# A change to a kernel

A Trainium2 kernel in raw Bass. Each change is traced through the code before it is run; then its result is given, and at the end why.

## The inputs

From the reference program:

~~~python
kernel_name = 'mk_gnn_preln_d4_gnn_r16_031f81'
~~~

The reference program's inputs, by name, type and shape:

~~~text
x: float32 [6250, 128]
src: int32 [100000]
dst: int32 [100000]
edge_attr_128: float32 [100000, 128]
L0_gnn_w1: float32 [128, 128]
L0_gnn_b1: float32 [128]
L0_gnn_w2: float32 [128, 128]
L0_gnn_b2: float32 [128]
L1_gnn_Wq: float32 [128, 128]
L1_gnn_bq: float32 [128]
L1_gnn_Wk: float32 [128, 128]
L1_gnn_bk: float32 [128]
L1_gnn_Wv: float32 [128, 128]
L1_gnn_bv: float32 [128]
L1_gnn_We: float32 [128, 128]
L1_gnn_Wskip: float32 [128, 128]
L1_gnn_bskip: float32 [128]
L1_gnn_Wbeta: float32 [384, 1]
L1_gnn_ln_gamma: float32 [128]
L1_gnn_ln_beta: float32 [128]
L2_gnn_W_neigh1: float32 [128, 128]
L2_gnn_b_neigh1: float32 [128]
L2_gnn_W_self1: float32 [128, 128]
L2_gnn_b_self1: float32 [128]
L2_gnn_W_neigh2: float32 [128, 128]
L2_gnn_b_neigh2: float32 [128]
L2_gnn_W_self2: float32 [128, 128]
L2_gnn_b_self2: float32 [128]
L3_gnn_W_src: float32 [128, 128]
L3_gnn_b_src: float32 [128]
L3_gnn_W_dst: float32 [128, 128]
L3_gnn_b_dst: float32 [128]
L3_gnn_W_edge: float32 [256, 128]
L3_gnn_b_edge: float32 [128]
L3_gnn_W_gate: float32 [384, 3]
L3_gnn_b_gate: float32 [3]
~~~

## The kernel

This version passes the check below. Parts that the changes do not touch are left out, as marked.

~~~python
import numpy as np
import concourse.bass as bass
from concourse import mybir
from contextlib import ExitStack, contextmanager
P = 128
NODES, EDGES, D = 6250, 100000, 128
HEADS = 8
HEAD_DIM = D // HEADS
BLOCKS = -(-NODES // P)
TAIL = NODES - (BLOCKS - 1) * P
TILES = -(-EDGES // P)
STEPS_MAX = TILES + BLOCKS - 1
# ... lines 13 to 18 left out
PAIRS = -(-TILES // 2)
# ... lines 20 to 25 left out
VBLOCKS = -(-(NODES + PAIRS + 1) // P)
VSTEPS = VBLOCKS + BLOCKS - 1
# ... lines 28 to 45 left out
GROUP = 7
GROUPS = BLOCKS // GROUP
# ... lines 48 to 64 left out
EPS = 1e-5
# ... lines 66 to 76 left out
BIASES = """L0_b2 L1_bq L1_bk L1_bv L1_bskip L1_gamma L1_beta L1_Wbeta_out L1_Wbeta_skip
# ... lines 78 to 82 left out
def edge_loop(engine, stages, turns=TURNS):
# ... lines 84 to 96 left out
def pair_loop(engine, count, step):
    with engine.Fori(0, count // 2) as i:
        for s in range(2):
            step(i * 2 + s, s)
    for n in range(count // 2 * 2, count):
        step(n, n % 2)
class Chain:
    def __init__(self, engine, sem):
        self.engine, self.sem, self.count, self.turn = engine, sem, 0, None
    def after(self, instruction):
        instruction.then_inc(self.sem, 1)
        self.count += 1
        self.engine.wait_ge(self.sem, self.count if self.turn is None else self.turn + self.count)
# ... lines 110 to 118 left out
def program(nc, a, out):
    F32, I32, BF16 = mybir.dt.float32, mybir.dt.int32, mybir.dt.bfloat16
    ALU, ACT, AX = mybir.AluOpType, mybir.ActivationFunctionType, mybir.AxisListType
    PE, DVE, SP, ACTIVATION = (mybir.EngineType.PE, mybir.EngineType.DVE, mybir.EngineType.SP,
                               mybir.EngineType.Activation)
    ds = bass.ds
    with ExitStack() as ctx:
# ... lines 126 to 154 left out
        acc_flat = sb("acc", [P, BLOCKS * ATT_W])
        def by_block(flat, n=BLOCKS, width=D):
            return flat[:, 0:n * width].rearrange("p (b f) -> p b f", f=width)
        x, h, t, w, acc = (by_block(v) for v in (x_flat, h_flat, t_flat, w_flat, acc_flat))
        stat = sb("stat", [P, 8, BLOCKS])
        dinv, half_dinv, half_dinv2, inv_deg, root_deg = (
# ... lines 161 to 189 left out
        w_logit = sb("w_logit", [P, 8])
# ... lines 191 to 222 left out
        halves = part(attr_t_flat, 0, (BLOCKS, 6))
# ... lines 224 to 243 left out
        before = sb("before", [P, CHUNKS], I32)
# ... lines 245 to 303 left out
        ps = ctx.enter_context(nc.psum_tensor("ps", [P, 8 * BANK], F32))
# ... lines 305 to 308 left out
        def sem(name):
            if name not in sems:
                sems[name] = ctx.enter_context(nc.semaphore(name))
            return sems[name]
# ... lines 313 to 322 left out
        def weight(name):
            return weights_once[:, WEIGHTS_ONCE.index(name), :] if name in WEIGHTS_ONCE else weights[:, WEIGHTS.index(name), :]
# ... lines 325 to 423 left out
        def pairs_dve(dve, chain):
# ... lines 425 to 452 left out
            nc.vector.tensor_tensor(v_begun, v_tops.unsqueeze(1).broadcast_to((P, PAIR_CHUNKS, VBLOCKS)),
                                    pair_small[:, 5, :].unsqueeze(2).broadcast_to((P, PAIR_CHUNKS, VBLOCKS)), ALU.is_ge).then_inc(sem("asked"), 1)
# ... lines 455 to 563 left out
        def node_ends_dve(dve, chain, deg):
# ... lines 565 to 567 left out
            chain.after(nc.vector.scalar_tensor_tensor(node_v[:, 0, :], rows_i[:, 0, :], 1.0, rows_i[:, 1, :], ALU.add, ALU.subtract))
# ... lines 569 to 573 left out
            chain.after(nc.vector.tensor_tensor(node_v[:, 2, :], node_v[:, 2, :], node_v[:, 1, :], ALU.subtract))
# ... lines 575 to 595 left out
        def v_steps_dve(dve, chain):
# ... lines 597 to 607 left out
            nc.vector.scalar_tensor_tensor(col(V_COUNT), col(V_LAST), 1.0, col(V_FIRST), ALU.add, ALU.subtract).then_inc(sem("asked"), 1)
            dve.wait_ge(sem("answered"), ANSWERED.index("v_summed") + 1)
            chain.after(nc.vector.tensor_tensor(col(V_START), banks(4)[:, 2 * BLOCKS:2 * BLOCKS + 1], col(V_COUNT), ALU.subtract))
            nc.vector.tensor_tensor(col(V_LEAD), col(V_FIRST), col(V_START), ALU.subtract).then_inc(sem("asked"), 1)
# ... lines 612 to 614 left out
            chain.after(nc.vector.tensor_tensor(v_diff[:, 1:VBLOCKS], v_wide[:, 1, 1:VBLOCKS], v_wide[:, 1, 0:VBLOCKS - 1], ALU.subtract))
            chain.after(nc.vector.tensor_scalar(v_junk[:, 0:VBLOCKS], v_wide[:, 0, 0:VBLOCKS], number, None, ALU.is_le, ALU.add, accum_out=col(V_NO)))
            chain.after(nc.vector.scalar_tensor_tensor(v_junk[:, P:P + VBLOCKS], v_wide[:, 0, 0:VBLOCKS], number, v_diff[:, 0:VBLOCKS],
# ... lines 618 to 621 left out
            nos, its_block = banks(3)[:, 2 * P:2 * P + VSTEPS], banks(3)[:, 3 * P:3 * P + VSTEPS]
# ... lines 623 to 628 left out
            with chain.loop(VSTEPS // U, 1) as i:
# ... lines 630 to 634 left out
            chain.after(nc.vector.scalar_tensor_tensor(rel_v, rel_v, -1.0, v_bad, ALU.add, ALU.subtract))
# ... lines 636 to 644 left out
        HALVES = 2 * VBLOCKS
# ... lines 646 to 648 left out
        assert 2 * (VBLOCKS - 1 - LATER_V) + PAIR_STEPS + 2 == VSTEPS and BEHIND % 2 == 0
# ... lines 650 to 665 left out
        def split_act(act, j, source):
            def high(g):
                act.wait_ge(sem("source_ready"), j * GROUPS + g + 1)
                nc.scalar.activation(group(xs, g)[:, :, 0:D], group(source, g), ACT.Copy).then_inc(sem("high_ready"), 1)
            def middle(g):
                act.wait_ge(sem("left_ready"), j * GROUPS + g + 1)
                nc.scalar.activation(group(xs, g)[:, :, D:2 * D], group(left_over, g), ACT.Copy).then_inc(sem("middle_ready"), 1)
            for g in range(GROUPS + 1):
                if g < GROUPS:
                    high(g)
                if g >= 1:
                    middle(g - 1)
        def split_dve(dve, j, source, make):
            def left(g):
                dve.wait_ge(sem("high_ready"), j * GROUPS + g + 1)
                nc.vector.tensor_tensor(group(left_over, g), group(source, g), group(xs, g)[:, :, 0:D], ALU.subtract).then_inc(sem("left_ready"), 1)
            def low(g):
                dve.wait_ge(sem("middle_ready"), j * GROUPS + g + 1)
                dve.wait_ge(sem("left_ready"), j * GROUPS + g + 1)
                nc.vector.tensor_tensor(group(xs, g)[:, :, 2 * D:SPLIT], group(left_over, g), group(xs, g)[:, :, D:2 * D],
                                        ALU.subtract).then_inc(sem("xs_ready"), 1)
# ... lines 687 to 693 left out
        def dense_pe(pe, j):
            def multiply(v, s, turn, first=False):
                wait(pe, sem("y_ready"), j * VBLOCKS + v - 1)
                at = banks(s)[:, 0:SPLIT]
                for hf in range(2):
                    pe.wait_ge(adj_in[2 * s + hf], 16 * (turn + j * (VBLOCKS // 2) + 1))
# ... lines 700 to 705 left out
            def combine(s, n, block):
                pe.wait_ge(sem("hot_v_ready"), j * VSTEPS + s + 1)
                if not isinstance(s, int) or s >= STEP_RING:
                    pe.wait_ge(sem("sum_added"), s + (j * VSTEPS - STEP_RING + 1))
                nc.tensor.matmul(combined(n), hot_v[:, n % STEP_RING, :], one(y, block), start=True, stop=True).then_inc(sem("summed"), 1)
            def combine_pair(v, first, n, blocks):
                pe.wait_ge(sem("y_ready"), v + j * VBLOCKS)
                for e in range(PAIR_STEPS):
                    combine(first + e, n + e, blocks[e])
            blocks = registers(PE, v_row, 0, PAIR_STEPS * (PEELED - LATER_V), VBLOCKS - 1)
# ... lines 716 to 719 left out
            with pe.Fori(PEELED // 2, VBLOCKS // 2) as i:
                blocks = registers(PE, v_row, i * 4 - 2 * LATER_V, 2 * PAIR_STEPS, VBLOCKS - 1)
                for s in range(2):
                    multiply(i * 2 + s, s, i)
# ... lines 724 to 738 stand in the diff
                dve.wait_ge(sem("y_high"), j * VBLOCKS + v + 1)
                dve.sem_inc(sem("turn"), 1)
                nc.vector.tensor_tensor(one(y, v), one(y, v), banks(s)[:, D:2 * D], ALU.add).then_inc(sem("y_middle"), 1)
                dve.wait_ge(sem("y_middle"), j * VBLOCKS + v + 1)
                dve.sem_inc(sem("turn"), 1)
                nc.vector.tensor_tensor(one(y, v), one(y, v), banks(s)[:, 2 * D:SPLIT], ALU.add).then_inc(sem("y_ready"), 1)
            def make_hots(first, n):
                for e in range(PAIR_STEPS):
                    nc.vector.tensor_tensor(hot_v[:, (n + e) % STEP_RING, :], iota[:], rel_v[:, ds(first + e, 1)].broadcast_to((P, P)),
                                            ALU.is_equal).then_inc(sem("hot_v_ready"), 1)
            def add_pair(first, n, blocks):
                for e in range(PAIR_STEPS):
                    dve.wait_ge(sem("summed"), j * VSTEPS + first + (e + 1))
                    wait(dve, sem("sum_added"), j * VSTEPS + first + e)
                    nc.vector.tensor_tensor(one(acc, blocks[e]), one(acc, blocks[e]), combined(n + e), ALU.add).then_inc(sem("sum_added"), 1)
            for v in range(LATER_V):
                take(v, v % 2)
            make_hots(0, 0)
            blocks = registers(DVE, b_row, 0, PAIR_STEPS, BLOCKS - 1)
            take(LATER_V, LATER_V % 2)
            make_hots(PAIR_STEPS, PAIR_STEPS)
            add_pair(0, 0, blocks)
            def turn(i, behind=lambda v: None):
                blocks = registers(DVE, b_row, i * 4 - 2 * LATER_V, 2 * PAIR_STEPS, BLOCKS - 1)
                for s in range(2):
                    take(i * 2 + s, s)
                    add_pair(i * 4 + (2 * s - 2 * LATER_V), 2 * s - 2 * LATER_V, blocks[2 * s:])
                    make_hots(i * 4 + (2 * s - 2 * LATER_V + PAIR_STEPS), 2 * s - 2 * LATER_V + PAIR_STEPS)
                    behind(i * 2 + s)
            def complete_at(v):
                dve.wait_ge(sem("sum_added"), j * VSTEPS + 2 * (v - LATER_V) + PAIR_STEPS)
                complete(v - EARLY_FROM)
            turns = (VBLOCKS if complete is None else EARLY_FROM) // 2
            with dve.Fori((LATER_V + 1) // 2, turns) as i:
                turn(i)
            for i in range(turns, VBLOCKS // 2):
                turn(i, complete_at)
            blocks = registers(DVE, b_row, VSTEPS - PAIR_STEPS, PAIR_STEPS, BLOCKS - 1)
            add_pair(VSTEPS - PAIR_STEPS, VSTEPS - PAIR_STEPS, blocks)
            dve.wait_ge(sem("sum_added"), (j + 1) * VSTEPS)
        def group(v, g):
            return v[:, ds(g * GROUP, GROUP), :]
        def group_nodes(v, g):
            return v[:, ds(g * GROUP, GROUP)].unsqueeze(2).broadcast_to((P, GROUP, D))
        LEFT_RING = 3
        left_ring = [part(work, (2 + k) * GROUP * D, (GROUP, D)) for k in range(LEFT_RING)]
        def split_products_act(act, j, products, ahead=lambda g: None):
            def high(g):
                nc.scalar.activation(group(xs, g)[:, :, 0:D], products.output(act, g, 0), ACT.Copy).then_inc(sem("high_ready"), 1)
            def middle(g):
                act.wait_ge(sem("left_ready"), j * GROUPS + g + 1)
                nc.scalar.activation(group(xs, g)[:, :, D:2 * D], left_ring[g % LEFT_RING], ACT.Copy).then_inc(sem("middle_ready"), 1)
# ... lines 791 to 793 left out
            for g in range(GROUPS):
# ... lines 795 to 798 left out
                high(g)
# ... lines 800 to 802 left out
        def split_products_dve(dve, j, products):
            def left(g):
                dve.wait_ge(sem("high_ready"), j * GROUPS + g + 1)
                nc.vector.tensor_tensor(left_ring[g % LEFT_RING], products.output(dve, g, 0), group(xs, g)[:, :, 0:D],
                                        ALU.subtract).then_inc(sem("left_ready"), 1)
                dve.wait_ge(sem("left_ready"), j * GROUPS + g + 1)
                dve.sem_inc(sem("g_used"), 1)
            def low(g):
                dve.wait_ge(sem("middle_ready"), j * GROUPS + g + 1)
                nc.vector.tensor_tensor(group(xs, g)[:, :, 2 * D:SPLIT], left_ring[g % LEFT_RING], group(xs, g)[:, :, D:2 * D],
                                        ALU.subtract).then_inc(sem("xs_ready"), 1)
# ... lines 814 to 819 left out
        class Products:
            all = []
            def __init__(self, event, source, outputs, function=ACT.Copy, turned=lambda g: stage_t[g % 2]):
                self.event, self.source, self.outputs, self.function, self.turned = event, source, outputs, function, turned
                self.src0 = GROUPS * sum(p.event is not None for p in self.all)
# ... lines 825 to 830 left out
            def copy(self, act, g):
                act.wait_ge(sem("g_t"), self.src0 + g + 1)
                nc.scalar.activation(self.turned(g), banks(0, 2)[:, 0:GROUP * P].rearrange("p (b f) -> p b f", f=P),
                                     self.function).then_inc(sem("g_t_copied"), 1)
            def act(self, act, ahead=lambda g: None):
                ahead(0)
                ahead(1)
                for g in range(GROUPS):
                    self.copy(act, g)
                    if g + 2 < GROUPS:
                        ahead(g + 2)
            def pe(self, pe, sums=0):
                def turn(g):
                    pe.wait_ge(sem(self.event), g + 1)
                    wait(pe, sem("g_t_copied"), self.src0 + g)
                    for j in range(GROUP):
                        last = nc.tensor.transpose(banks(0, 2)[:, j * P:(j + 1) * P], self.source[:, g * GROUP + j, :], ident[:])
                    last.then_inc(sem("g_t"), 1)
                def multiply(g):
                    pe.wait_ge(sem("g_t_copied"), self.src0 + (g + 1 if self.event is not None else 0))
                    for o, (matrix, columns, _) in enumerate(self.outputs):
                        wait(pe, sem("g_used"), self.out0 + max(self.number(g, o) - OUT_SETS + 1, 0))
                        pe.sem_inc(sem("turn"), 1)
                        for j in range(GROUP):
                            last = nc.tensor.matmul(self.place(g, o)[:, j, 0:columns], self.turned(g)[:, j, :], matrix, start=True, stop=True)
                        last.then_inc(sem("g_out"), 1)
                if self.event is None:
                    for g in range(GROUPS):
                        multiply(g)
                    return
                turn(0)
                for g in range(GROUPS):
                    if g + 1 < GROUPS:
                        turn(g + 1)
                    if g == 0:
                        wait(pe, sem("sum_added"), sums)
                    multiply(g)
# ... lines 868 to 879 left out
        def with_bias(target, name):
            return lambda g, src: nc.vector.tensor_tensor(group(target, g), src, bias(name, GROUP), ALU.add)
        def onto(target):
            return lambda g, src: nc.vector.tensor_tensor(group(target, g), group(target, g), src, ALU.add)
        def onto_scaled(target, source, by, g):
            for j in range(GROUP):
                b = g * GROUP + j
# ... lines 887 to 893 stand in the diff
            wide = b_logit[:].unsqueeze(1).broadcast_to((P, GROUP, 8))
            nc.vector.tensor_tensor(group(logits_src, g), src[:, :, 0:4], wide[:, :, 0:4], ALU.add)
            return nc.vector.tensor_tensor(group(logits_dst, g), src[:, :, 4:8], wide[:, :, 4:8], ALU.add)
        def take_skip(g, src):
            return nc.vector.tensor_scalar(stat[:, 6, ds(g * GROUP, GROUP)], src[:, :, 0], b_skip_beta[:], None, ALU.add)
        p_l0 = Products("l0_ready", acc, [(weight("L0_w1"), D, take_l0)], ACT.Relu)
        p_qkv = Products("qkv_ready", h, [(weight("L1_Wk"), D, with_bias(acc, "L1_bk")), (weight("L1_Wv"), D, with_bias(w, "L1_bv"))],
                         turned=lambda g: group(t, g))
        p_q = Products(None, h, [(weight("L1_Wskip"), D, with_bias(h, "L1_bskip")), (w_skip_beta[:], 1, take_skip),
# ... lines 903 to 923 stand in the diff
                b = g * GROUP + j
# ... lines 925 to 941 stand in the diff
                    b = g * GROUP + j
                    last = nc.scalar.activation(target[:, ds(b, 1), :].rearrange("p b f -> p (b f)"),
                                                source[:, ds(b, 1), :].rearrange("p b f -> p (b f)"), function,
# ... lines 945 to 952 stand in the diff
        ATT_TURN0 = TURN0[ATT_PASS]
        RING2 = 2
        def part_weights(k, i, r):
# ... lines 956 to 961 left out
        UNROLLED = STRETCH_PARTS[0] // PARTS
        STORE_BACK, LOAD_BACK, WEIGHT_BACK, WEIGH_BACK, HOT_BACK, SUM_BACK, ADD_BACK = 3, 29, 30, 31, 31, 32, 33
# ... lines 964 to 984 left out
        def part_of(k, i, r, back):
            at = FIRST_PART[k] + r - back
            n = i * PARTS + at
            if isinstance(n, int):
                of = stretch_of(max(n, 0))
            else:
                of = k if back < UNROLLED * PARTS else k - 1
            return n, of, i + (at - FIRST_PART[of]) // PARTS, at % PARTS
# ... lines 993 to 1026 left out
        def att_sp(sp, k):
            def step(i, r):
# ... lines 1029 to 1034 left out
                m, of, turn, rm = part_of(k, i, r, LOAD_BACK)
                if summed_in_loop(k, m):
# ... lines 1037 to 1039 left out
                    value_load(sp, m, turn + FIRST_PART[of] // PARTS, rm)
# ... lines 1041 to 1079 left out
        def weighed(engine, of, turn, r):
            engine.wait_ge(sem("exp_ready"), FIRST_PIECE[of + 1])
            engine.wait_ge(value_in[r], 32 * (turn + FIRST_PART[of] // PARTS + 1))
            engine.sem_inc(sem("turn"), 1)
            at = msg_att[:, r * U:(r + 1) * U, 0:D].rearrange("p u (h d) -> p u h d", h=HEADS)
            return at, part_weights(of, turn, r).unsqueeze(3).broadcast_to((P, U, HEADS, HEAD_DIM))
        def weigh_dve(dve, of, turn, r):
            at, wide = weighed(dve, of, turn, r)
            nc.vector.tensor_tensor(at, at, wide, ALU.mult).then_inc(sem("msg_weighed"), 1)
        def att_pool(pool):
            pool.wait_ge(sem("table_out"), KV_TABLE)
            pool.wait_ge(sem("g_out"), p_qkv.out0 + p_qkv.number(GROUPS, 0))
# ... lines 1092 to 1100 left out
        def weights_act(act, m, of, turn, r):
            wait(act, sem("win_done"), (m - PARTS + 1) * U)
            act.sem_inc(sem("turn"), 1)
            act.wait_ge(sem("exp_ready"), FIRST_PIECE[of + 1])
            nc.scalar.activation(msg_att[:, r * U:(r + 1) * U, D:ATT_W], part_weights(of, turn, r), ACT.Copy).then_inc(sem("msg_weights"), 1)
        def hot_act(act, m, r):
# ... lines 1107 to 1109 left out
            nc.scalar.activation(hot_sum[:, r * U:(r + 1) * U, :], banks(1), ACT.Relu, bias=1.0, scale=-1.0).then_inc(sem("hot_by_act"), 1)
# ... lines 1111 to 1115 left out
        def att_act(act, k):
            def copy(n, r):
# ... lines 1118 to 1121 left out
                nc.scalar.activation(hot_t[:, r % RING2], banks(1), ACT.Relu, bias=1.0, scale=-1.0).then_inc(sem("att_copied"), 1)
            def step(i, r):
# ... lines 1124 to 1131 left out
                m, of, turn, rm = part_of(k, i, r, WEIGHT_BACK)
# ... lines 1133 to 1156 left out
        def job_act(act, k, name, g):
            piece = slice(g * U * P, (g + 1) * U * P)
            target, source = {
# ... lines 1160 to 1170 left out
            nc.scalar.activation(target, source, ACT.Copy).then_inc(sem("job_copied"), 1)
# ... lines 1172 to 1176 left out
        def tail_act(act):
            act.wait_ge(sem("exp_ready"), FIRST_PIECE[STRETCHES])
            for m in range(TAIL_PART, ALL_PARTS):
# ... lines 1180 to 1184 left out
                nc.scalar.activation(tail_hot(m).rearrange("p u n -> p (u n)"), banks(6 + m % TAIL_HOTS), ACT.Relu, bias=1.0, scale=-1.0).then_inc(sem("hot_by_act"), 1)
        def att_pe(pe, k):
# ... lines 1187 to 1230 left out
            def step(i, r):
                p = i * PARTS + r if k and isinstance(i, int) else None
                n, of, local, _ = part_of(k, i, r, 0)
# ... lines 1234 to 1243 left out
                m, of, local, rm = part_of(k, i, r, HOT_BACK)
# ... lines 1245 to 1285 left out
        def att_dve(dve, chain, k):
# ... lines 1287 to 1320 left out
            def step(i, r, pair=0, half=0):
                n, of, turn, rn = part_of(k, i, r, 2)
# ... lines 1323 to 1325 left out
                m, of, turn, rm = part_of(k, i, r, WEIGH_BACK)
# ... lines 1327 to 1410 left out
        def join_runs(dve, chain, k):
# ... lines 1412 to 1431 left out
            if k:
                nc.vector.tensor_copy(carry_run(ROW_LEFT)[:, :, 0], ended_before)
                chain.after(nc.vector.tensor_tensor(factor[0], ended_before, head_run(ROW_FIRST)[:, :, 0], ALU.subtract))
# ... lines 1435 to 1456 left out
        def take_max(dve, chain, k):
            for g in range(RUN_PARTS[k]):
                dve.wait_ge(sem("job_copied"), job_number(k, "back", g) + 1)
                piece = slice(g * U * P, (g + 1) * U * P)
                nc.vector.tensor_tensor(scores[k % 2][:, piece], scores[k % 2][:, piece], resets_all[:, piece], ALU.subtract).then_inc(sem("turn_used"), 1)
# ... lines 1462 to 1470 left out
        def beta_act(act):
            act.wait_ge(sem("beta_dve"), 1)
            nc.scalar.activation(stat[:, 1, :], stat[:, 0, :], ACT.Exp, scale=-1.0).then_inc(sem("beta_exp"), 1)
        def att_end_dve(dve, chain):
            sums = by_block(acc_flat, BLOCKS, ATT_W)
            rz = part(edge_flat, 0, (BLOCKS, HEADS))
            def by_head(v, g):
                return group(v, g)[:, :, 0:D].rearrange("p b (h d) -> p b h d", h=HEADS)
            def normalise(g):
                nc.vector.tensor_tensor(by_head(w, g), by_head(sums, g), group(rz, g).unsqueeze(3).broadcast_to((P, GROUP, HEADS, HEAD_DIM)),
                                        ALU.mult).then_inc(sem("att_out"), 1)
            def weigh_out(g):
                dve.wait_ge(sem("att_out"), g + 1)
                nc.vector.tensor_tensor(group(h, g), group(w, g), bias("L1_Wbeta_out", GROUP), ALU.mult).then_inc(sem("out_weighed"), 1)
            def sum_out(g):
                dve.wait_ge(sem("out_weighed"), g + 1)
                nc.vector.tensor_reduce(stat[:, 0, ds(g * GROUP, GROUP)], group(h, g), AX.X, ALU.add).then_inc(sem("beta_out"), 1)
            chain.after(nc.vector.tensor_scalar(rz, sums[:, :, D:ATT_W], 0.5, None, ALU.max))
            chain.after(nc.vector.reciprocal(rz, rz))
# ... lines 1490 to 1497 left out
            nc.vector.tensor_tensor(stat[:, 0, :], stat[:, 0, :], stat[:, 6, :], ALU.add).then_inc(sem("beta_dve"), 1)
            dve.wait_ge(sem("h_moved"), 32)
            for g in range(GROUPS):
                nc.vector.tensor_tensor(group(t, g), group(t, g), group(w, g), ALU.subtract).then_inc(sem("mix_out"), 1)
            dve.wait_ge(sem("beta_exp"), 1)
            chain.after(nc.vector.tensor_scalar(stat[:, 1, :], stat[:, 1, :], 1.0, None, ALU.add))
            chain.after(nc.vector.reciprocal(stat[:, 2, :], stat[:, 1, :]))
            dve.sem_inc(sem("beta_dve"), 1)
            with chain.loop(GROUPS, 1) as g:
                dve.wait_ge(sem("mix_scaled"), g + 1)
# ... lines 1508 to 1514 stand in the diff
            def shift_rows(g):
                dve.wait_ge(sem("att_weighted"), g + 1)
                nc.vector.tensor_tensor(group(w, g), group(w, g), bias("L1_beta", GROUP), ALU.add).then_inc(sem("att_affine"), 1)
            def onto_x(g):
                dve.wait_ge(sem("att_affine"), g + 1)
                nc.vector.scalar_tensor_tensor(group(x, g), group(w, g), 0.0, group(x, g), ALU.max, ALU.add).then_inc(sem("x_mixed"), 1)
# ... lines 1521 to 1531 left out
        def scale_nodes(act, g, target, factor, event):
            for j in range(GROUP):
                b = g * GROUP + j
                at = target[:, ds(b, 1), :].rearrange("p b f -> p (b f)")
                last = nc.scalar.activation(at, at, ACT.Copy, scale=factor(b))
            last.then_inc(sem(event), 1)
        def mix_act(act):
            act.wait_ge(sem("beta_dve"), 2)
            with act.Fori(0, GROUPS) as g:
                act.wait_ge(sem("mix_out"), g + 1)
                act.sem_inc(sem("turn"), 1)
                scale_nodes(act, g, t, lambda b: stat[:, 2, ds(b, 1)], "mix_scaled")
# ... lines 1544 to 1548 left out
        def gate_pool(pool):
            for g in (GROUPS - 2, GROUPS - 1):
                pool.wait_ge(*gate_stored(g))
            pool.wait_ge(sem("g_out"), p_gate.out0 + p_gate.number(GROUPS, 0))
# ... lines 1553 to 1559 left out
        def gate_act(act):
# ... lines 1561 to 1563 left out
            def copy(i, r):
# ... lines 1565 to 1567 left out
                nc.scalar.activation(hot_t[:, r % RING2], banks(0), ACT.Relu, bias=1.0, scale=-1.0).then_inc(sem("gate_copied"), 1)
                if not isinstance(i, int) or i:
                    act.wait_ge(sem("win_done"), gate_sums.done0 + U * ((i - 1) * PARTS + r + 1))
                nc.scalar.activation(hot[:, r * U:(r + 1) * U, :], banks(1), ACT.Relu, bias=1.0, scale=-1.0).then_inc(sem("gate_copied"), 1)
# ... lines 1572 to 1606 left out
        def gate_dve(dve, chain):
            def logits(i, r):
# ... lines 1609 to 1616 left out
                nc.vector.tensor_tensor(z, z, gate_max[r % RING2].unsqueeze(2).broadcast_to((P, U, 4)),
                                        ALU.subtract).then_inc(sem("gate_in"), 1)
            def gates(i, r):
# ... lines 1620 to 1623 left out
                nc.vector.reciprocal(gate_max[r % RING2], gate_sum[r % RING2]).then_inc(sem("gate_step"), 1)
# ... lines 1625 to 1643 left out
            with dve.Fori(0, GROUPS) as g:
                nc.vector.tensor_tensor(group(sums, g), group(sums, g), group(sums2, g), ALU.add).then_inc(sem("gates_summed"), 1)
            with chain.loop(GROUPS, 1) as g:
                dve.wait_ge(sem("gate1_part"), g + 1)
                dve.sem_inc(sem("turn"), 1)
                at = group(sums, g)[:, :, 0:D]
                chain.after(nc.vector.tensor_tensor(at, at, group(t, g), ALU.add))
                dve.wait_ge(sem("gate2_part"), g + 1)
                dve.sem_inc(sem("turn"), 1)
                nc.vector.tensor_tensor(group(x, g), at, group(w, g), ALU.add).then_inc(sem("out_ready"), 1)
# ... lines 1654 to 1659 left out
        def gate_end_pool(pool):
            sums = by_block(acc_flat, BLOCKS, GATE_W)
            with pool.Fori(0, GROUPS) as g:
                pool.wait_ge(sem("gates_summed"), g + 1)
                pool.sem_inc(sem("turn"), 1)
                pool.tensor_tensor(group(w, g), group(w, g), group(sums, g)[:, :, GATE2:GATE2 + 1].broadcast_to((P, GROUP, D)),
# ... lines 1666 to 1668 left out
                pool.tensor_tensor(group(w, g), group(w, g), group(x, g), ALU.add).then_inc(sem("gate2_part"), 1)
        L0_B1, B_SRC, B_DST, B_EDGE = range(4)
        derived = banks(6)
        def derived_pe(pe):
# ... lines 1673 to 1679 left out
            product(0, D, [(weight("L0_w1"), weight("L0_w2t"))])
            product(D, D, [(bias_wide[:, L0_B1], weight("L0_w2t"))])
            product(2 * D, 3, [(weight("L3_Wsrc_t"), gate[0]), (weight("L3_Wedge_src_t"), gate[2])])
            product(2 * D + 4, 3, [(weight("L3_Wdst_t"), gate[1]), (weight("L3_Wedge_dst_t"), gate[2])])
            product(2 * D + 8, 3, [(bias_wide[:, B_SRC], gate[0])])
            product(2 * D + 12, 3, [(bias_wide[:, B_DST], gate[1]), (bias_wide[:, B_EDGE], gate[2])]).then_inc(sem("derived"), 1)
        def derived_dve(dve, chain):
            dve.wait_ge(sem("weights_in"), 16 * 7)
            nc.vector.tensor_copy(bias_wide, bias_cols[:].unsqueeze(2).broadcast_to((P, 4, D))).then_inc(sem("bias_wide"), 1)
            chain.after(nc.vector.memset(w_logit[:], 0.0))
            chain.after(nc.vector.memset(b_logit[:], 0.0))
            def add(into, other, op=ALU.add):
                target = biases[:, BIASES.index(into), :]
                chain.after(nc.vector.tensor_tensor(target, target, biases_once[:, BIASES_ONCE.index(other), :], op))
# ... lines 1694 to 1697 left out
            chain.after(nc.vector.tensor_copy(weight("L0_w1"), derived[:, 0:D]))
            chain.after(nc.vector.tensor_tensor(biases[:, BIASES.index("L0_b2"), :], biases[:, BIASES.index("L0_b2"), :], derived[:, D:2 * D], ALU.add))
            skip_beta = biases[:, BIASES.index("L1_Wbeta_skip"), :]
            add("L1_Wbeta_skip", "L1_Wbeta_diff", ALU.subtract)
            for rows_k, result in ((weight("L1_Wskip"), w_skip_beta), (biases[:, BIASES.index("L1_bskip"), :], b_skip_beta)):
                chain.after(nc.vector.tensor_tensor(bias_wide[:, 0, :], rows_k, skip_beta, ALU.mult))
                chain.after(nc.vector.tensor_reduce(result[:], bias_wide[:, 0, :], AX.X, ALU.add))
            wide_q = biases[:, BIASES.index("L1_bq"), :]
            chain.after(nc.vector.tensor_scalar(wide_q, wide_q, 1.0 / HEAD_DIM ** 0.5, None, ALU.mult))
            for k in range(2):
                chain.after(nc.vector.tensor_copy(w_logit[:, 4 * k:4 * k + 3], derived[:, 2 * D + 4 * k:2 * D + 4 * k + 3]))
# ... lines 1709 to 1711 left out
        def _(sp):
# ... lines 1713 to 1757 left out
            for g in range(GROUPS):
                sp.wait_ge(sem("g_used"), p_qkv.out0 + p_qkv.number(g, 1) + 1)
                for k, source in enumerate((acc, w)):
                    sp.dma_start(blocks_of(node_rows(tab_kv)[:, :, k * D:(k + 1) * D], g), blocks_of(source, g)).then_inc(sem("table_out"), 16)
# ... lines 1762 to 1770 left out
            with nc.allow_non_contiguous_dma(reason="four logits of each node"):
                for g in range(GROUPS):
                    sp.wait_ge(sem("g_used"), p_gate.out0 + p_gate.number(g, 2) + 1)
                    for columns, source in ((slice(0, D), acc), (slice(D, KV), h), (slice(KV, GATE_ROW), logits_src)):
                        sp.dma_start(blocks_of(node_rows(tab_gate)[:, :, columns], g), blocks_of(source, g)).then_inc(gate_stored(g)[0], 16)
# ... lines 1776 to 1820 left out
            att_pool(pool)
            gate_pool(pool)
            gate_end_pool(pool)
        @block.scalar
# ... lines 1825 to 1831 stand in the diff
            dense_act(act, 0)
# ... lines 1833 to 1857 stand in the diff
        def _(pe):
            pe.wait_ge(sem("tiles_compared"), 1)
            for c in range(TILE_CHUNKS):
                nc.tensor.matmul(banks(5)[:, 0:BLOCKS], place_from[:, c, :], block_is[:, c, :], start=c == 0, stop=False, skip_group_check=True)
# ... lines 1862 to 1875 left out
                    at = (n * CHUNKS + c) * P
                    last = nc.tensor.transpose(ps[:, at:at + P], edge_f[k][:, c, :], ident[:])
            last.then_inc(sem("rows_t"), 1)
            derived_pe(pe)
            pe.wait_ge(sem("cols_ready"), 1)
            dense_pe(pe, 0)
            dense_pe(pe, 1)
            p_l0.pe(pe)
            p_qkv.pe(pe)
            p_q.pe(pe)
            pe.wait_ge(sem("g_used"), p_q.out0 + p_q.number(GROUPS, 0))
            for k in range(STRETCHES):
                att_pe(pe, k)
            tail_pe(pe)
            p_sage1.pe(pe)
# ... lines 1891 to 1897 stand in the diff
        @block.vector
        def _(dve):
            chain = Chain(dve, sem("dve_chain"))
            dve.wait_ge(sem("consts"), 6)
# ... lines 1902 to 1922 left out
            chain.after(nc.vector.tensor_tensor(tile_ends[:, 0, :], blk[:, 1, :], blk[:, 0, :], ALU.subtract))
            chain.after(nc.vector.tensor_scalar(setup[:, 1, :], tile_ends[:, 0, :], 1.0, None, ALU.add))
            chain.after(nc.vector.tensor_tensor_scan(setup[:, 2, :], setup[:, 1, :], setup[:, 3, :], 0.0, ALU.add, ALU.add))
            chain.after(nc.vector.tensor_tensor(setup[:, 2, :], setup[:, 2, :], setup[:, 1, :], ALU.subtract))
            chain.after(nc.vector.tensor_tensor(setup[:, 4, :], setup[:, 0, :], setup[:, 2, :], ALU.subtract))
            chain.after(nc.vector.tensor_copy(setup[:, 5, 0:1], setup[:, 4, 0:1]))
            chain.after(nc.vector.tensor_tensor(setup[:, 5, 1:TILES], setup[:, 4, 1:TILES], setup[:, 4, 0:TILES - 1], ALU.subtract))
# ... lines 1930 to 1937 left out
            nc.vector.tensor_scalar(step_i[:, 1, :], step_f[:, 2, :], float(BLOCKS - 1), None, ALU.min)
            chain.after(nc.vector.tensor_scalar(step_i[:, 2, :], step_f[:, 0, :], float(P), -float(P), ALU.mult, ALU.add))
            dve.sem_inc(sem("step_tables"), 1)
            same_dve(dve, chain, FIRST_BATCHES, BATCHES)
# ... lines 1942 to 1948 stand in the diff
                chain.after(nc.vector.tensor_tensor(next_rows[:, of_group, :], next_rows_i[:, of_group, :],
                                                    node_no[:, of_group].unsqueeze(2).broadcast_to((P, GROUP, P)), ALU.is_le))
                chain.after(nc.vector.tensor_reduce(up_to[:, of_group], next_rows[:, of_group, :], AX.X, ALU.add))
            chain.after(nc.vector.scalar_tensor_tensor(up_to, full_tiles, float(P), up_to, ALU.mult, ALU.add))
            nc.vector.tensor_scalar(up_to, up_to, float(EDGES), None, ALU.min).then_inc(sem("up_to"), 1)
            deg = stat[:, 0, :]
            dve.wait_ge(sem("up_to_before"), 1)
            chain.after(nc.vector.tensor_tensor(deg, up_to, banks(7)[:, 0:BLOCKS], ALU.subtract))
            chain.after(nc.vector.tensor_scalar(inv_deg[:], deg, 1.0, None, ALU.max))
            chain.after(nc.vector.reciprocal(inv_deg[:], inv_deg[:]))
            nc.vector.tensor_scalar(stat[:, 3, :], deg, 1.0, None, ALU.add).then_inc(sem("var_ready"), 1)
            chain.after(nc.vector.tensor_scalar(root_deg[:], deg, 1.0, None, ALU.add))
            rsqrt_dve(dve, chain, 1, dinv[:])
# ... lines 1962 to 1971 left out
            chain.after(nc.vector.tensor_tensor(edge_f[REL], edge_f[LAST], base, ALU.subtract))
# ... lines 1973 to 1995 left out
            chain.after(nc.vector.tensor_scalar(half_dinv[:], dinv[:], 0.5, None, ALU.mult))
            chain.after(nc.vector.tensor_tensor(half_dinv2[:], half_dinv[:], dinv[:], ALU.mult))
# ... lines 1998 to 2008 left out
            def scaled_rows(g):
                dve.wait_ge(sem("h0_ready"), g + 1)
                nc.vector.tensor_tensor(group(acc, g), group(t, g), group_nodes(dinv[:], g), ALU.mult).then_inc(sem("source_ready"), 1)
            split_dve(dve, 0, acc, scaled_rows)
            chain.after(nc.vector.tensor_tensor(t, t, by_node(root_deg[:]), ALU.mult))
            chain.after(nc.vector.tensor_tensor(acc, acc, t, ALU.add))
            dense_dve(dve, 0)
            def second_rows(g):
# ... lines 2017 to 2029 stand in the diff
                    if k < GROUPS:
                        nc.vector.tensor_tensor(group(x, k), group(x, k), group(h, k), ALU.add).then_inc(sem("x_added"), 1)
                dve.wait_ge(sem("x_added"), g + 1)
            p_q.dve(dve, residual)
            dve.wait_ge(sem("x_added"), GROUPS)
            dve.sem_inc(sem("win_added"), TURN)
            for k in range(STRETCHES):
# ... lines 2037 to 2043 stand in the diff
            chain.after(nc.vector.tensor_tensor(x, x, bias("L2_bn2"), ALU.add))
            def first_layer(g):
                onto_scaled(t, lambda j: acc[:, g * GROUP + j, :], inv_deg, g).then_inc(sem("h3_ready"), 1)
            dense_dve(dve, 2, first_layer)
            first_layer(EARLY_GROUPS)
            split_products_dve(dve, 3, p_sage2)
            chain.after(nc.vector.memset(acc_flat[:, 0:BLOCKS * D], 0.0))
            def second_layer(g):
# ... lines 2052 to 2060 stand in the diff
                dve.wait_ge(*gate_stored(g))
                dve.sem_inc(sem("turn"), 1)
                for flat in (acc_flat, h_flat):
# ... lines 2064 to 2069 stand in the diff
            p_gate_dst.dve(dve)
            gate_dve(dve, chain)
def kernel(**inputs):
    import concourse.bacc as bacc
    from concourse.bass_utils import run_bass_kernel_spmd as run
    v = {n.replace("_gnn", ""): np.asarray(array) for n, array in inputs.items()}
    src, dst, attr = v["src"], v["dst"], v["edge_attr_128"]
    pad = TILES * P - EDGES
    dst_tiles = np.concatenate([dst, np.full(pad + P, NO_NODE, dst.dtype)]).reshape(TILES + 1, P)
    src_tiles = np.concatenate([src, np.zeros(pad, src.dtype)]).reshape(TILES, P)
# ... lines 2080 to 2082 left out
    stacked = {"L0_w1": v["L0_w1"], "L0_w2t": v["L0_w2"].T, "L1_Wq": v["L1_Wq"], "L1_Wk": v["L1_Wk"], "L1_Wv": v["L1_Wv"],
               "L1_We": v["L1_We"], "L1_Wskip": v["L1_Wskip"], "L2_Wn1t": v["L2_W_neigh1"].T, "L2_Ws1t": v["L2_W_self1"].T,
               "L2_Wn2t": v["L2_W_neigh2"].T, "L2_Ws2t": v["L2_W_self2"].T, "L3_Wsrc": v["L3_W_src"], "L3_Wdst": v["L3_W_dst"],
# ... lines 2086 to 2091 left out
    arrays = {
# ... lines 2093 to 2104 left out
        "bias_cols": np.stack([v["L0_b1"], v["L3_b_src"], v["L3_b_dst"], v["L3_b_edge"]], axis=1),
# ... lines 2106 to 2115 left out
~~~

## The check

Each version is built for the chip and then run in the instruction-level simulator with its race detector on. The run must end, and the outputs must be finite and agree with the reference within bounds. A version can fail by a data race, a semaphore race, a deadlock, NaN or inf, wrong values, a read of memory that it has not written, or a refusal by the build. The simulator fills memory that was never written with NaN and refuses most reads of bytes that still belong to an earlier tile.

## Change 1, to the kernel above

~~~diff
--- before.py
+++ after.py
@@ -724,15 +724,23 @@
                     combine_pair(i * 2 + s, i * 4 + (2 * s - 2 * LATER_V), 2 * s - 2 * LATER_V, blocks[2 * s:])
             blocks = registers(PE, v_row, VSTEPS - PAIR_STEPS, PAIR_STEPS, VBLOCKS - 1)
             combine_pair(VBLOCKS, VSTEPS - PAIR_STEPS, VSTEPS - PAIR_STEPS, blocks)
-        def dense_act(act, j):
+        def dense_act(act, j, behind_sums=None):
             def high(v, s):
                 act.wait_ge(sem("adj_used"), j * HALVES + v * 2 + 2)
                 act.sem_inc(sem("turn"), 1)
                 nc.scalar.activation(one(y, v), banks(s)[:, 0:D], ACT.Copy).then_inc(sem("y_high"), 1)
-            pair_loop(act, VBLOCKS, high)
+            if behind_sums is None:
+                pair_loop(act, VBLOCKS, high)
+                return
+            pair_loop(act, NORM_AT + 1 - (NORM_AT + 1) % 2, high)
+            for v in range(NORM_AT + 1 - (NORM_AT + 1) % 2, VBLOCKS):
+                high(v, v % 2)
+                if v == NORM_AT + 1:
+                    behind_sums()
         BLOCK_BEHIND = LATER_V + (BEHIND + 1) // 2
         EARLY_GROUPS = GROUPS - 1
         EARLY_FROM = VBLOCKS - EARLY_GROUPS
+        NORM_AT = EARLY_FROM + GROUPS // 2
         assert EARLY_FROM % 2 == 0 and (EARLY_GROUPS * GROUP - 1) + BLOCK_BEHIND <= EARLY_FROM
         def dense_dve(dve, j, complete=None):
             def take(v, s):
@@ -887,7 +895,7 @@
                 last = nc.vector.scalar_tensor_tensor(target[:, b, :], source(j), by[:, b:b + 1], target[:, b, :], ALU.mult, ALU.add)
             return last
         def take_l0(g, src):
-            return onto_scaled(x, lambda j: src[:, j, :], half_dinv, g)
+            return nc.vector.tensor_tensor(group(x, g), group(x, g), src, ALU.add)
         def take_queries(g, src):
             return nc.vector.scalar_tensor_tensor(group(t, g), src, 1.0 / HEAD_DIM ** 0.5, bias("L1_bq", GROUP), ALU.mult, ALU.add)
         def take_logits(g, src):
@@ -903,21 +911,23 @@
                                  (weight("L1_Wq"), D, take_queries)], turned=lambda g: group(t, g))
         p_sage1 = Products("h2_ready", acc, [(weight("L2_Wn1t"), D, None), (weight("L2_Ws1t"), D, with_bias(t, "L2_bn1"))])
         p_sage2 = Products("h3_ready", t, [(weight("L2_Wn2t"), D, None), (weight("L2_Ws2t"), D, onto(x))], ACT.Relu)
-        p_gate = Products("gate_ready", h, [(weight("L3_Wsrc"), D, with_bias(acc, "L3_b_src")), (w_logit[:], 8, take_logits),
+        p_gate = Products("gate_ready", acc, [(weight("L3_Wsrc"), D, with_bias(acc, "L3_b_src")), (w_logit[:], 8, take_logits),
                                             (weight("L3_Wedge_src"), D, lambda g, src: nc.vector.tensor_copy(group(h, g), src))],
                           turned=lambda g: group(t, g))
         p_gate_dst = Products(None, h, [(weight("L3_Wedge_dst"), D, with_bias(w, "L3_b_edge")), (weight("L3_Wdst"), D, with_bias(t, "L3_b_dst"))],
                               turned=lambda g: group(t, g))
-        def root_act(act, m):
+        NORM_GROUPS = GROUPS // 2 + 1
+        NORM_FIRST, NORM_LATER = slice(0, NORM_GROUPS * GROUP), slice(NORM_GROUPS * GROUP, BLOCKS)
+        def root_act(act, m, of=slice(0, BLOCKS)):
             act.wait_ge(sem("var_ready"), m + 1)
-            nc.scalar.activation(stat[:, 4, :], stat[:, 3, :], ACT.Sqrt).then_inc(sem("root_ready"), 1)
-        def rsqrt_dve(dve, chain, m, result):
+            nc.scalar.activation(stat[:, 4, of], stat[:, 3, of], ACT.Sqrt).then_inc(sem("root_ready"), 1)
+        def rsqrt_dve(dve, chain, m, result, of=slice(0, BLOCKS)):
             dve.wait_ge(sem("root_ready"), m + 1)
-            chain.after(nc.vector.reciprocal(stat[:, 5, :], stat[:, 4, :]))
-            chain.after(nc.vector.tensor_tensor(stat[:, 6, :], stat[:, 5, :], stat[:, 5, :], ALU.mult))
-            chain.after(nc.vector.tensor_tensor(stat[:, 6, :], stat[:, 6, :], stat[:, 3, :], ALU.mult))
-            chain.after(nc.vector.tensor_scalar(stat[:, 6, :], stat[:, 6, :], -0.5, 1.5, ALU.mult, ALU.add))
-            chain.after(nc.vector.tensor_tensor(result, stat[:, 5, :], stat[:, 6, :], ALU.mult))
+            chain.after(nc.vector.reciprocal(stat[:, 5, of], stat[:, 4, of]))
+            chain.after(nc.vector.tensor_tensor(stat[:, 6, of], stat[:, 5, of], stat[:, 5, of], ALU.mult))
+            chain.after(nc.vector.tensor_tensor(stat[:, 6, of], stat[:, 6, of], stat[:, 3, of], ALU.mult))
+            chain.after(nc.vector.tensor_scalar(stat[:, 6, of], stat[:, 6, of], -0.5, 1.5, ALU.mult, ALU.add))
+            chain.after(nc.vector.tensor_tensor(result, stat[:, 5, of], stat[:, 6, of], ALU.mult))
         late_halves = part(logits_flat, 0, (BLOCKS, 6))
         def norm_stats(source, g, halves=halves):
             for j in range(GROUP):
@@ -925,17 +935,21 @@
                 last = nc.vector.bn_stats(halves[:, ds(b, 1), :].rearrange("p b k -> p (b k)"),
                                           source[:, ds(b, 1), :].rearrange("p b f -> p (b f)"))
             last.then_inc(sem("stats_done"), 1)
-        def norm_end(dve, chain, norm, m, halves=halves):
-            dve.wait_ge(sem("stats_done"), GROUPS * (norm + 1))
-            mean_even, sq_even, mean_odd, sq_odd = (halves[:, :, k] for k in (1, 2, 4, 5))
-            chain.after(nc.vector.tensor_tensor(stat[:, 0, :], mean_even, mean_odd, ALU.subtract))
-            chain.after(nc.vector.tensor_tensor(stat[:, 2, :], sq_even, sq_odd, ALU.add))
-            chain.after(nc.vector.tensor_tensor(stat[:, 0, :], stat[:, 0, :], stat[:, 0, :], ALU.mult))
-            chain.after(nc.vector.tensor_scalar(stat[:, 2, :], stat[:, 2, :], 1.0 / D, EPS, ALU.mult, ALU.add))
-            nc.vector.scalar_tensor_tensor(stat[:, 3, :], stat[:, 0, :], 0.25, stat[:, 2, :], ALU.mult, ALU.add).then_inc(sem("var_ready"), 1)
-            chain.after(nc.vector.tensor_tensor(stat[:, 1, :], mean_even, mean_odd, ALU.add))
-            rsqrt_dve(dve, chain, m, stat[:, 7, :])
-            nc.vector.scalar_tensor_tensor(stat[:, 2, :], stat[:, 1, :], -0.5, stat[:, 7, :], ALU.mult, ALU.mult).then_inc(sem("norm_ready"), 1)
+        def norm_vars(dve, chain, stats, halves=halves, of=slice(0, BLOCKS)):
+            dve.wait_ge(sem("stats_done"), stats)
+            mean_even, sq_even, mean_odd, sq_odd = (halves[:, of, k] for k in (1, 2, 4, 5))
+            chain.after(nc.vector.tensor_tensor(stat[:, 0, of], mean_even, mean_odd, ALU.subtract))
+            chain.after(nc.vector.tensor_tensor(stat[:, 2, of], sq_even, sq_odd, ALU.add))
+            chain.after(nc.vector.tensor_tensor(stat[:, 0, of], stat[:, 0, of], stat[:, 0, of], ALU.mult))
+            chain.after(nc.vector.tensor_scalar(stat[:, 2, of], stat[:, 2, of], 1.0 / D, EPS, ALU.mult, ALU.add))
+            nc.vector.scalar_tensor_tensor(stat[:, 3, of], stat[:, 0, of], 0.25, stat[:, 2, of], ALU.mult, ALU.add).then_inc(sem("var_ready"), 1)
+            chain.after(nc.vector.tensor_tensor(stat[:, 1, of], mean_even, mean_odd, ALU.add))
+        def norm_scales(dve, chain, m, of=slice(0, BLOCKS)):
+            rsqrt_dve(dve, chain, m, stat[:, 7, of], of)
+            nc.vector.scalar_tensor_tensor(stat[:, 2, of], stat[:, 1, of], -0.5, stat[:, 7, of], ALU.mult, ALU.mult).then_inc(sem("norm_ready"), 1)
+        def norm_end(dve, chain, stats, m, halves=halves, of=slice(0, BLOCKS)):
+            norm_vars(dve, chain, stats, halves, of)
+            norm_scales(dve, chain, m, of)
         def norm_rows(norm, source, function, event):
             def rows_of(act, g, target):
                 for j in range(GROUP):
@@ -945,8 +959,8 @@
                                                 bias=stat[:, 2, ds(b, 1)], scale=stat[:, 7, ds(b, 1)])
                 last.then_inc(sem(event), 1)
             return rows_of
-        def norm_act(act, norm, source, target, function, event):
-            act.wait_ge(sem("norm_ready"), norm + 1)
+        def norm_act(act, norm, ready, source, target, function, event):
+            act.wait_ge(sem("norm_ready"), ready)
             with act.Fori(0, GROUPS) as g:
                 norm_rows(norm, source, function, event)(act, g, target)
         TAIL_PART = ALL_PARTS - SUM_LAG
@@ -1508,7 +1522,7 @@
                 dve.sem_inc(sem("turn"), 1)
                 chain.after(nc.vector.tensor_tensor(group(w, g), group(w, g), group(t, g), ALU.add))
                 norm_stats(w, g)
-            norm_end(dve, chain, 2, 3)
+            norm_end(dve, chain, 3 * GROUPS, 4)
             def scale_rows(g):
                 dve.wait_ge(sem("att_normed"), g + 1)
                 nc.vector.tensor_tensor(group(w, g), group(w, g), bias("L1_gamma", GROUP), ALU.mult).then_inc(sem("att_weighted"), 1)
@@ -1825,7 +1839,7 @@
         def _(act):
             counts_act(act)
             root_act(act, 0)
-            norm_act(act, 0, x, t, ACT.Relu, "h0_ready")
+            norm_act(act, 0, 1, x, t, ACT.Relu, "h0_ready")
             root_act(act, 1)
             node_ends_act(act)
             split_act(act, 0, acc)
@@ -1833,25 +1847,34 @@
             split_act(act, 1, acc)
             dense_act(act, 1)
             p_l0.act(act)
-            root_act(act, 2)
+            root_act(act, 2, NORM_FIRST)
             act.wait_ge(sem("norm_ready"), 2)
-            p_qkv.act(act, lambda g: norm_rows(1, x, ACT.Relu, "qkv_ready")(act, g, h))
+            def qkv_rows(g):
+                if g == NORM_GROUPS:
+                    root_act(act, 3, NORM_LATER)
+                    act.wait_ge(sem("norm_ready"), 3)
+                norm_rows(1, x, ACT.Relu, "qkv_ready")(act, g, h)
+            p_qkv.act(act, qkv_rows)
             for k in range(STRETCHES):
                 att_act(act, k)
             tail_act(act)
             beta_act(act)
             mix_act(act)
-            root_act(act, 3)
-            norm_act(act, 2, w, w, ACT.Identity, "att_normed")
             root_act(act, 4)
-            act.wait_ge(sem("norm_ready"), 4)
+            norm_act(act, 2, 4, w, w, ACT.Identity, "att_normed")
+            root_act(act, 5)
+            act.wait_ge(sem("norm_ready"), 5)
             split_products_act(act, 2, p_sage1, lambda g: norm_rows(3, x, ACT.Relu, "h2_ready")(act, g, acc))
             dense_act(act, 2)
             split_products_act(act, 3, p_sage2)
-            dense_act(act, 3)
-            root_act(act, 5)
-            act.wait_ge(sem("norm_ready"), 5)
-            p_gate.act(act, lambda g: norm_rows(4, x, ACT.Relu, "gate_ready")(act, g, h))
+            dense_act(act, 3, lambda: root_act(act, 6, NORM_FIRST))
+            act.wait_ge(sem("norm_ready"), 6)
+            def gate_norm_rows(g):
+                if g == NORM_GROUPS:
+                    root_act(act, 7, NORM_LATER)
+                    act.wait_ge(sem("norm_ready"), 7)
+                norm_rows(4, x, ACT.Relu, "gate_ready")(act, g, acc)
+            p_gate.act(act, gate_norm_rows)
             gate_act(act)
             gate_end_act(act)
         @block.tensor
@@ -1891,7 +1914,7 @@
             dense_pe(pe, 2)
             p_sage2.pe(pe, 3 * VSTEPS)
             dense_pe(pe, 3)
-            p_gate.pe(pe)
+            p_gate.pe(pe, 4 * VSTEPS)
             p_gate_dst.pe(pe)
             pe.wait_ge(sem("g_used"), p_gate_dst.out0 + p_gate_dst.number(GROUPS, 0))
             gate_pe(pe)
@@ -1942,7 +1965,7 @@
             dve.wait_ge(sem("x_in"), 32)
             with dve.Fori(0, GROUPS) as g:
                 norm_stats(x, g)
-            norm_end(dve, chain, 0, 0)
+            norm_end(dve, chain, GROUPS, 0)
             for g in range(GROUPS):
                 of_group = slice(g * GROUP, (g + 1) * GROUP)
                 dve.wait_ge(sem("next_in"), 16 * BLOCKS)
@@ -2017,13 +2040,17 @@
                 nc.vector.tensor_tensor(group(acc, g), group(acc, g), group_nodes(half_dinv2[:], g), ALU.mult).then_inc(sem("source_ready"), 1)
             split_dve(dve, 1, acc, second_rows)
             chain.after(nc.vector.tensor_tensor(acc, acc, t, ALU.add))
-            dense_dve(dve, 1)
-            dve.sem_inc(sem("l0_ready"), GROUPS)
+            def halved(g):
+                nc.vector.tensor_tensor(group(acc, g), group(acc, g), group_nodes(half_dinv[:], g), ALU.mult).then_inc(sem("l0_ready"), 1)
+            dense_dve(dve, 1, halved)
+            halved(EARLY_GROUPS)
             def l0_stats(g):
                 dve.wait_ge(sem("g_used"), p_l0.out0 + g + 1)
                 norm_stats(x, g)
+                if g == NORM_GROUPS - 1:
+                    norm_end(dve, chain, GROUPS + NORM_GROUPS, 2, of=NORM_FIRST)
             p_l0.dve(dve, behind=l0_stats)
-            norm_end(dve, chain, 1, 2)
+            norm_end(dve, chain, 2 * GROUPS, 3, of=NORM_LATER)
             p_qkv.dve(dve)
             def residual(g):
                 for k in ((0, 1) if g == 0 else (g + 1,)):
@@ -2037,7 +2064,7 @@
                 att_dve(dve, chain, k)
             tail_dve(dve, chain)
             att_end_dve(dve, chain)
-            norm_end(dve, chain, 3, 4)
+            norm_end(dve, chain, 4 * GROUPS, 5)
             dve.sem_inc(sem("dense_open"), 2)
             split_products_dve(dve, 2, p_sage1)
             chain.after(nc.vector.memset(acc_flat[:, 0:BLOCKS * D], 0.0))
@@ -2052,9 +2079,12 @@
                 onto_scaled(x, lambda j: acc[:, g * GROUP + j, :], inv_deg, g).then_inc(sem("mean_added"), 1)
                 dve.wait_ge(sem("mean_added"), g + 1)
                 norm_stats(x, g, late_halves)
+                if EARLY_FROM + g == NORM_AT:
+                    norm_vars(dve, chain, 4 * GROUPS + NORM_GROUPS, late_halves, NORM_FIRST)
+                if EARLY_FROM + g == NORM_AT + 1:
+                    norm_scales(dve, chain, 6, NORM_FIRST)
             dense_dve(dve, 3, second_layer)
             second_layer(EARLY_GROUPS)
-            norm_end(dve, chain, 4, 5, late_halves)
             zero_col = small[:, 0, 10 * U:10 * U + 1]
             chain.after(nc.vector.memset(zero_col, 0.0))
             def zero(g):
@@ -2064,6 +2094,8 @@
                     nc.vector.tensor_copy(flat[:, ds(g * GROUP * D, GROUP * D)], zero_col.broadcast_to((P, GROUP * D))).then_inc(sem("gate_zeroed"), 1)
             for g in range(GROUPS):
                 p_gate.outputs_dve(dve, g)
+                if g == 0:
+                    norm_end(dve, chain, 5 * GROUPS, 7, late_halves, NORM_LATER)
                 if g:
                     zero(g - 1)
             zero(GROUPS - 1)
~~~

### Trace

1. The diff, in order.
- `dense_act` gains `behind_sums`; `NORM_AT` is new. It touches `y_high`, PSUM banks 0 and 1, and `root_ready`.
- `take_l0` drops the `half_dinv` scale and adds `src` to x.
- `p_gate` takes its source from acc, not h.
- `root_act`, `rsqrt_dve` and the norm functions gain a block slice `of`; `norm_end` splits in two; `norm_act` takes an explicit `ready` count.
- Attention, scalar and vector blocks are renumbered on `var_ready`, `root_ready`, `norm_ready` and `stats_done`.
- ACT takes the l0 and gate norms in two parts.
- `p_gate.pe` gets `4 * VSTEPS`.
- `dense_dve(dve, 1, halved)` replaces the plain call plus `dve.sem_inc(sem("l0_ready"), GROUPS)`.
- `second_layer` runs norm parts inside the dense loop; the later part follows the first gate outputs.

2. Constants. BLOCKS = 49, GROUPS = 7, TILES = 782, PAIRS = 391. VBLOCKS = ceil(6642/128) = 52 and VSTEPS = 100. EARLY_GROUPS = 6, EARLY_FROM = 46, NORM_AT = 49, NORM_GROUPS = 4. The slices are 0:28 and 28:49, disjoint and covering all blocks.

3. Do the semaphore counts still line up? `var_ready` goes m = 0 (first norm), 1 (degree), 2 and 3 (l0), 4 (attention), 5 (h2), 6 and 7 (gate). ACT calls `root_act` 0 to 7 in that order. `norm_ready` becomes 1, then 2 and 3, 4, 5, then 6 and 7, and ACT waits for exactly those. `stats_done` is awaited at 7, 11, 14, 21, 28, 32, 35. Every count agrees.

4. Can the root in `dense_act(act, 3, ...)` hang? `pair_loop` covers v = 0..49. Then `high(50)`, `root_act(6)`, `high(51)`. DVE at v = 49 runs `second_layer(3)`, whose `norm_vars` waits for 32 and raises `var_ready` to 7. At v = 50 `take` needs `high(50)`, which ACT issues before the root; `norm_scales` then needs `root_ready` 7. `take(51)` needs `high(51)`, after the root. No cycle.

5. Can the l0 split hang? `l0_stats(3)` waits for root 2, which ACT issues only after `p_l0.act` has made copy(6). Copy(6) needs transpose turn 6, which PE issues after `multiply(4)`. That multiply waits for `g_used` of an output at least one behind 4, and DVE has used four (0 to 3) by then, so with two or more output sets it proceeds. For the gate, `ahead(4)` follows copy(2), which needs turn(2), after `multiply(0)`. DVE takes the three outputs of group 0 before `norm_end`, so ACT reaches root 7. No cycle here either.

6. Is the moved scale the same arithmetic? `p_l0` applies Relu to the transposed acc. half_dinv is half an inverse root of deg + 1, hence positive, so relu(s·a)·W = s·relu(a)·W. The value is unchanged.

7. Does `halved(g)` touch acc blocks too early? `complete_at(v)` waits for `sum_added` up to the pair of v. The assertion `(EARLY_GROUPS * GROUP - 1) + BLOCK_BEHIND <= EARLY_FROM` keeps blocks 0..41 finished from v = 46 on. `halved(6)` follows the final `dve.wait_ge(sem("sum_added"), (j + 1) * VSTEPS)`. PE reads acc group g only after `l0_ready` g + 1. These bytes are ordered.

8. What did the removed `dve.sem_inc(sem("l0_ready"), GROUPS)` order besides acc? It came after `dense_dve(dve, 1)`, whose last act waits for `sum_added` = 200. So PE could not begin `p_l0` before DVE had read every `combined(n)` out of PSUM. Now `l0_ready` is 1 at v = 46, 2 at v = 47 and 6 at v = 51, while `add_pair(98, 98, blocks)` is still to come.

9. Follow PE after `dense_pe(pe, 1)`. Its last act is `combine(98)` and `combine(99)`, which wait for `y_ready` = 104, so DVE and ACT have finished reading banks 0 and 1. `turn(0)` and `turn(1)` may write `banks(0, 2)` safely: they need `l0_ready` 1 and 2 and ACT's copy. Then, with g == 0, `wait(pe, sem("sum_added"), sums)` runs with `sums=0`, because the tensor block still says `p_l0.pe(pe)`. That wait holds nothing. `multiply(0)` next waits for `g_t_copied`, which comes from ACT alone; ACT's copy waits only for `g_t`. The `g_used` wait is for no output of this product yet. No edge leads from DVE's last `add_pair` to this matmul.

10. Does another wait supply that edge? `combine(99)` waits for `sum_added` only up to 99 − STEP_RING + 1 + 100, so sums still in the ring remain unread. `turn(6)` would supply it, since `halved(6)` follows everything, but `multiply(0)` to `multiply(4)` come before it in PE's order. `g_used` from `p_l0.dve` holds a multiply once the output sets wrap, which leaves the first write to each set without that wait.

11. Do output places and `combined(n)` share PSUM? Both definitions are left out. The printed code gives evidence: `p_sage2.pe(pe, 3 * VSTEPS)` waits for all sums exactly after a dense pass with an early callback, and the diff adds `4 * VSTEPS` to `p_gate` for the same reason. A product output of 7 × 128 fp32 fills two banks beside banks 0 and 1. The sums cannot sit in banks 0 and 1, since `turn(0)` of `p_sage2` runs before its wait. So the first output sets very probably cover the banks of the last sums. The Trainium skill's PSUM page says that a TensorE write and a VectorE read in one bank and quadrant at once is a collision, and that engines must be guarded by bank even at disjoint columns. DVE's read of `combined(98)` or `combined(99)` is then unordered with a matmul in that bank.

12. Gate checks. ACT writes acc groups 0..3 after `norm_ready` 6, and `second_layer` waited for `mean_added` on those groups; group 4 on waits for `norm_ready` 7, after all sums. `take_logits` of group 0 now precedes the read of `late_halves` for blocks 28:49, both perhaps in `logits_flat`; the layout of the logits is left out, so this stays open as a value risk.

13. Weighing. Counts, arithmetic and progress hold. The missing `2 * VSTEPS` for `p_l0.pe` leaves PSUM writes unordered with DVE's last reads, and a race detector sees that early in the run, ahead of any logit overlap. The forecast is a data race in PSUM between `p_l0`'s first matmuls and the last `add_pair` of dense pass 1.

Verdict before the run: it fails with a data race (chance of passing: 9 in 100).

### Result

The version failed with a data race.

~~~text
PsumBankConflict: PSUM bank conflict (core 0): PE WRITE(ps) and the earlier DVE READ(ps) both use PSUM bank 4, partitions 0-31, and nothing orders them: the earlier instruction is DVE instruction #1946 and engine PE is only synchronized with DVE instructions through #1944.
Prior Instruction I-44830 : DVE TensorTensor out=[dt.float32@acc_set:R[DVE_tmp_44835][[6664, 128], [1, 128]]] in=[dt.float32@acc_set:R[DVE_tmp_44835][[6664, 128], [1, 128]], dt.float32@ps_set+2048:[[4096, 128], [1, 128]]] op=AluOpType.add  update:S[sum_added]++1
Current Instruction I-23883 :  PE Matmult out=[dt.float32@ps_set+2048:[[4096, 128], [1, 128]]] in=[dt.float32@weights_set:[[1920, 128], [1, 128]], dt.float32@work_set+896:[[11392, 128], [1, 128]]] start_tensor_calc=True stop_tensor_calc=True tile_size=(128, 128) tile_position=(0, 0) 
~~~

## Trying a fix

Steps 9 to 11 found it. Both lines of the message carry `ps_set+2048`, which is 4 × 512 fp32, so bank 4: DVE's read is a sum of `add_pair`, PE's write a `p_l0` matmul. `p_l0.pe(pe)` leaves `sums=0`, so PE needs the count 2 × 100 = 200.

~~~diff
--- before.py
+++ after.py
@@ -1904,5 +1904,5 @@
             dense_pe(pe, 0)
             dense_pe(pe, 1)
-            p_l0.pe(pe)
+            p_l0.pe(pe, 2 * VSTEPS)
             p_qkv.pe(pe)
             p_q.pe(pe)
~~~

`multiply(0)` now waits for `sum_added` 200, which the last `add_pair` of dense pass 1 raises, so every sum is read before the first product write. No cycle arises: PE has already issued `combine(98)` and `combine(99)`, and DVE needs no `p_l0` result to finish the pass. The remaining risk is the gate: `take_logits` of group 0 precedes the read of `late_halves` for blocks 28 to 48, and that layout is left out. Chance of passing: 86 in 100.

The patched version failed with a data race.

~~~text
RaceCondition: Single-core race (core 0)
READ(logits) without proper synchronization with prior op WRITE(logits) which is DVE instruction #5359, but this READ is only synchronized with DVE instructions through #5356.
Prior Instruction I-59003 : DVE TensorTensor out=[dt.float32@logits_set+196:[[392, 128], [1, 28]]] in=[dt.float32@ps_set+2052:[[4096, 128], [128, 7], [1, 4]], dt.float32@b_logit_set+4:[[8, 128], [0, 7], [1, 4]]] op=AluOpType.add  update:S[g_used]++1
Current Instruction I-59008 : DVE TensorTensor wait:S[stats_done]>=35 out=[dt.float32@stat_set+28:[[392, 128], [1, 21]]] in=[dt.float32@logits_set+169:[[392, 128], [6, 21]], dt.float32@logits_set+172:[[392, 128], [6, 21]]] op=AluOpType.subtract  update:S[dve_chain]++1
~~~

### A second try, on top of the first

The PSUM conflict is gone, and a second fault that it hid now shows, the one step 12 left open. The prior line is `take_logits` writing `logits_dst` of group 0 at `logits_set+196`, elements 196 to 223. The current line is the first subtract of `norm_vars` for `NORM_LATER`, reading `late_halves` at 169 and 172 in steps of 6 over 21 blocks, elements up to 289 and 292. Blocks 32 to 37 hold 192 to 227, so their statistics are overwritten before being read; a wait between the two would only fix the wrong values. The change put `norm_end` behind `p_gate.outputs_dve(dve, 0)`. The reads must come before it. Hoisting all of `norm_end` could hang: its root follows copy(2) on ACT, hence `multiply(0)`, which may need a `g_used` of group 0. Only `norm_vars` moves.

~~~diff
--- before.py
+++ after.py
@@ -2086,4 +2086,5 @@
             dense_dve(dve, 3, second_layer)
             second_layer(EARLY_GROUPS)
+            norm_vars(dve, chain, 5 * GROUPS, late_halves, NORM_LATER)
             zero_col = small[:, 0, 10 * U:10 * U + 1]
             chain.after(nc.vector.memset(zero_col, 0.0))
@@ -2096,5 +2097,5 @@
                 p_gate.outputs_dve(dve, g)
                 if g == 0:
-                    norm_end(dve, chain, 5 * GROUPS, 7, late_halves, NORM_LATER)
+                    norm_scales(dve, chain, 7, NORM_LATER)
                 if g:
                     zero(g - 1)
~~~

`norm_vars` needs only `stats_done` 35, which `second_layer(6)` supplies, and each of its reads of `late_halves` is followed by a chain wait before `take_logits` writes. `var_ready` reaches 8 earlier, but only after `norm_scales` saw `root_ready` 7, so ACT's wait for 7 is past. `norm_scales` keeps its place, and progress with it. The `stat` columns 28 to 48 are disjoint from those ACT reads meanwhile. What remains is a fault in left-out lines that the first two hid. Chance of passing: 87 in 100.

The patched version passed the check.

The run confirms the added wait and the moved reads together, though not on a chip; neither hunk of the second try was tested alone. The patch cures both faults. It gives up two things: product writes of `p_l0` before the last sums of dense pass 1, and the place of the later `norm_vars` behind the first gate outputs. The early `halved` callbacks and the place of `norm_scales` stay. In the second try, "would only fix the wrong values" must be read as fixing them in place: a wait would order the accesses and leave the values wrong. The hang that it fears rests on a guess at the left-out number of output sets.

## Why change 1 failed

The first rule is on the Trainium skill's PSUM page: guard PSUM by bank and quadrant. Before the change, `dve.sem_inc(sem("l0_ready"), GROUPS)` stood after all 200 sums, so it ordered PE behind DVE's reads of PSUM as well as behind acc. By that page such accesses raise PSUM_COLLISION when they meet in time, and the colliding reads mostly get wrong data, so the result can be wrong on a chip. Since the bytes coincide, an early matmul could also replace an unread sum.

The second rule is that bytes used for two things must be read for the last time before the second use overwrites them. Before the change `norm_end(dve, chain, 4, 5, late_halves)` stood ahead of all gate outputs and kept it. In the changed order DVE itself issued the write before the read, so no semaphore could have made the statistics right.

The trace in hindsight. The forecast was right, by the real cause. Steps 8 to 10 decided it, and they hold: the early `l0_ready`, `sums=0`, and no other edge from the last sums. Step 6's "The value is unchanged" is true only up to fp32 rounding, since the scale now comes before the matmul.

Step 11 inferred shared banks from `p_sage2.pe(pe, 3 * VSTEPS)` because the definitions of `combined` and the output places are left out. The first message settles it.

Step 12 left open whether `take_logits` overwrites `late_halves`. The second message shows that it does, later in the run, as step 13 expected of the order of the two.

The patched version runs the callback of step 4, the l0 split of step 5 and the gate's root 7 behind the first outputs, and it ends. That bears out both steps on progress.

To carry over. When one increment placed after a whole phase is replaced by earlier per-group increments, list everything the old one ordered, including PSUM banks still being read, and check that the consumer's writes to those banks are still ordered after those reads, by a wait of their own or by another edge. When a read moves later, check what else writes the same buffer in between.
